# A change to a kernel

A Trainium2 kernel in Tile. Each change is traced through the code before it is run; then its result is given, and at the end why.

## The inputs

From the reference program:

~~~python
kernel_name = 'mk_gnn_preln_d2_gnn_r8_c8a63d'
~~~

The reference program's inputs, by name, type and shape:

~~~text
x: float32 [12500, 128]
src: int32 [400000]
dst: int32 [400000]
edge_type_8: int32 [400000]
edge_weight: float32 [400000]
L0_gnn_W1: float32 [257, 128]
L0_gnn_b1: float32 [128]
L0_gnn_W2: float32 [128, 128]
L0_gnn_b2: float32 [128]
L0_gnn_U1: float32 [256, 128]
L0_gnn_c1: float32 [128]
L0_gnn_U2: float32 [128, 128]
L0_gnn_c2: float32 [128]
L1_gnn_weight: float32 [4, 128, 128]
L1_gnn_w_comp: float32 [8, 4]
L1_gnn_root_weight: float32 [128, 128]
L1_gnn_bias: float32 [128]
~~~

## The kernel

This version passes the check below. Parts that the changes do not touch are left out, as marked.

~~~python
from contextlib import ExitStack
import concourse.bass as bass
import concourse.tile as tile
from concourse import mybir
from concourse.bass import ds
from concourse.masks import make_identity
from concourse._compat import with_exitstack
F32 = mybir.dt.float32
BF16 = mybir.dt.bfloat16
I32 = mybir.dt.int32
AF = mybir.ActivationFunctionType
ALU = mybir.AluOpType
AX = mybir.AxisListType
ET = mybir.EngineType
DRAM = bass.MemoryType.DRAM
PSUM = bass.MemoryType.PSUM
P = 128
D = 128
GT = 3
GE = GT * P
W = 39
KB = 3 * W
KW = KB + 9
QG = 4
CG = 64
CT = CG * GT
PG = 8
NS = 2
S = NS * P
# ... lines 30 to 38 stand in the diff
EPS = 1e-5
def dap(t, offset, ap):
    return bass.AP(tensor=t.tensor, offset=t.offset + offset, ap=ap)
def run_all(gen):
    while True:
        try:
            next(gen)
        except StopIteration as e:
            return e.value
def paced(gen, n):
    while True:
        for _ in range(n):
# ... lines 51 to 55 left out
class Tasks:
    def __init__(self):
        self.items = []
    def add(self, gen):
        self.items.append(gen)
# ... lines 61 to 64 left out
    def drain(self):
        while self.items:
            self.advance()
@with_exitstack
def gnn_kernel(ctx, tc, x, src_t, dst, dst_t, first, etype_t, weight, W1, b1, W2, b2, U1, c1, U2, c2,
               basis, w_comp, root, bias, out):
    nc = tc.nc
    N = x.shape[0]
    E = dst.shape[0]
    T = E // P
# ... lines 75 to 96 stand in the diff
    def window_rows(t, base):
# ... lines 98 to 113 stand in the diff
        return gt
    def load(name, ap, shape, dt=F32):
        t = const.tile(shape, dt, name=name)
        nc.scalar.dma_start(t, ap)
# ... lines 118 to 120 left out
    def load_values(tab, i0, n, top, engines):
        _, vals = nc.values_load_multi_w_load_instructions(
            tab[0:1, i0:i0 + n], engines=engines, min_val=0, max_val=top,
            skip_runtime_bounds_check_because="dst is a node's number, and the rest is clamped on the chip")
        return vals
    def norm_steps(pool, tiles, tag, bufs=None):
        n = len(tiles)
        pc = tiles[0].shape[0]
        st = pool.tile([P, n, 6], F32, name="st" + tag, bufs=bufs)
# ... lines 130 to 132 left out
        y_ = pool.tile([P, n], F32, name="rs" + tag, bufs=bufs)
# ... lines 134 to 144 left out
        nc.vector.tensor_scalar(t.bitcast(I32), v.bitcast(I32), 1, None, op0=ALU.logical_shift_right)
        yield
        nc.vector.tensor_scalar(y.bitcast(I32), t.bitcast(I32), -1.0, float(0x5f3759df), op0=ALU.mult, op1=ALU.add)
        for _ in range(3):
# ... lines 149 to 151 left out
            nc.vector.scalar_tensor_tensor(t, t, -0.5, v, op0=ALU.mult, op1=ALU.mult)
            yield
            nc.vector.scalar_tensor_tensor(y, t, 1.5, y, op0=ALU.add, op1=ALU.mult)
        yield
        nc.vector.scalar_tensor_tensor(nm[:pc], mv[:pc, :, 0], -1.0, y, op0=ALU.mult, op1=ALU.mult)
        return y_, nm
    def norm_relu(h, x_, rs, nm, j):
        pc = x_.shape[0]
        nc.scalar.activation(h, x_, AF.Relu, bias=nm[:pc, j:j + 1], scale=rs[:pc, j:j + 1])
# ... lines 161 to 205 stand in the diff
            di = pre.tile([P, GE + 1], I32, name="di")
            if e0 == 0:
                nc.vector.memset(di[0:1, 0:1], -1)
                nc.sync.dma_start(di[0:1, 1:1 + w], dap(dst, 0, [[w, 1], [1, w]]))
                if qn > 1:
                    nc.sync.dma_start(di[1:qn, :1 + w], dap(dst, GE - 1, [[GE, qn - 1], [1, w + 1]]))
            else:
                nc.sync.dma_start(di[:qn, :1 + w], dap(dst, e0 - 1, [[GE, qn], [1, w + 1]]))
            wf = pre.tile([P, GE], F32, name="wf")
            nc.sync.dma_start(wf[:qn, :w], dap(weight, e0, [[GE, qn], [1, w]]))
# ... lines 216 to 219 left out
            rm = pre.tile([P, 2, GE], BF16, name="rm")
            eq = pre.tile([P, GE], F32, name="eq")
            nc.vector.tensor_scalar(rm[:qn, 0, :w], df[:qn, 1:w + 1], df[:qn, 1:2], None, op0=ALU.subtract)
            yield
            nc.vector.tensor_sub(eq[:qn, :w], df[:qn, 0:w], df[:qn, 1:w + 1])
            lim = pre.tile([P, 2], F32, name="lim")
            nc.vector.tensor_reduce(lim[:qn, 0:1], eq[:qn, :w], axis=AX.X, op=ALU.max)
            yield
            nc.vector.scalar_tensor_tensor(lim[:qn, 1:2], df[:qn, w:w + 1], float(1 - W), df[:qn, 1:2],
                                           op0=ALU.add, op1=ALU.subtract)
            nc.vector.tensor_max(lim[:qn, 0:1], lim[:qn, 0:1], lim[:qn, 1:2])
            nc.vector.tensor_max(worst[:qn, :], worst[:qn, :], lim[:qn, 0:1])
            yield
# ... lines 233 to 254 stand in the diff
        nc.sync.dma_start(bs[:, :gn], dap(first, g0, [[0, P], [1, gn]]))
        if ends:
            nx = pre.tile([P, CT], I32, name="nx")
            nc.sync.dma_start(nx[0:P - 1, :n], dst_t[1:P, t0:t0 + n])
            last = t0 + n == T
            m = n - 1 if last else n
            if last:
                nc.vector.memset(nx[P - 32:P, n - 1:n], N)
                nc.sync.dma_start(nx[P - 32:P - 1, n - 1:n], dst_t[P - 31:P, T - 1:T])
# ... lines 264 to 267 left out
        rel1 = pre.tile([P, CG, GT], F32, name="rel1", bufs=2)
        dt3 = dt.rearrange("p (g j) -> p g j", j=GT)
        for ga, gb, jn in ((0, n // GT, GT), (n // GT, gn, n % GT)):
# ... lines 271 to 280 left out
        re1 = pre.tile([P, CT], F32, name="re1", bufs=2)
# ... lines 282 to 294 left out
    with tc.manual_schedule():
        tasks = Tasks()
        si0 = load_sources(0)
        ident = const.tile([P, P], F32, name="ident")
        make_identity(nc, ident)
        iota1 = const.tile([P, W], F32, name="iota1")
        nc.gpsimd.iota(iota1, pattern=[[1, W]], base=1, channel_multiplier=0,
                       allow_small_or_imprecise_dtypes=True)
        win3 = const.tile([P, W], F32, name="win3")
        nc.gpsimd.iota(win3, pattern=[[3, W]], base=2, channel_multiplier=0,
                       allow_small_or_imprecise_dtypes=True)
# ... lines 306 to 311 stand in the diff
        nc.scalar.dma_start(firsti, first.rearrange("(o g) -> o g", o=1))
        b1c = load("b1c", column(b1), [D, 1])
        c1c = load("c1c", column(c1), [D, 1])
        w2 = load("w2", W2, [D, D])
# ... lines 316 to 319 left out
        vb = load("vb", basis.rearrange("b i o -> i b o"), [D, NB, D])
        wcb = load("wcb", dap(w_comp, 0, [[0, P], [NB, R], [1, NB]]), [P, R, NB])
        Ls = const.tile([KW, NL, D], BF16, name="Ls")
        rows3 = const.tile([3, 5, D], BF16, name="rows3")
# ... lines 324 to 331 stand in the diff
            nc.vector.tensor_scalar(wless, win3, pidx, None, op0=ALU.is_lt)
            nc.vector.reduce_sum(prow, wless, axis=AX.X)
# ... lines 334 to 339 stand in the diff
            nc.vector.tensor_copy(vp[:, 0], vecs)
            nc.vector.tensor_sub(vr[:, 0], vecs, vp[:, 0])
            yield
            nc.vector.tensor_copy(vp[:, 1], vr[:, 0])
# ... lines 344 to 352 left out
            for k in range(3):
                nc.sync.dma_start(Ls[KB + 3 * k:KB + 3 * k + 3, :, :], dap(CV, 0, [[5 * D, 3], [0, NL], [1, D]]))
        with ExitStack() as s0:
            big = s0.enter_context(tc.tile_pool(name="big", bufs=1))
            hT = big.tile([D, N], F32, name="hT")
            def hcols(n0, cols, t):
                return hT[:, n0 + t:n0 + cols:NT]
            chunk_si, chunk_re1, quads, norms, wins, rels = {0: si0}, {}, {}, {}, {}, {}
            st = [dict() for _ in range(G)]
            def prepare(c):
                if c:
# ... lines 364 to 375 stand in the diff
                while b0 < len(chunks):
                    n = BATCHES[min(bi, len(BATCHES) - 1)]
                    cs = list(range(b0, min(len(chunks), b0 + n)))
                    if chunks[cs[-1]][1] < CN and len(cs) > 1:
# ... lines 380 to 387 left out
                def load_x(c):
                    n0, cols = chunks[c]
# ... lines 390 to 397 left out
                def turn(c):
                    n0, cols = chunks[c]
                    pc = cols // NT
                    bi, j = place_of[c]
                    rs, nm = scale[bi]
# ... lines 403 to 408 left out
                def keep(c):
                    n0, cols = chunks[c]
                    nc.vector.tensor_copy(hT[:, n0:n0 + cols].rearrange("d (p t) -> d t p", t=NT),
                                          pts.pop(c)[:, :, :cols // NT])
                def a_rows(c):
                    n0, cols = chunks[c]
                    pas[c] = prop.tile([P, NT, D], F32, name="pa")
                    for t in range(NT):
                        nc.tensor.matmul(pas[c][:cols // NT, t, :], hcols(n0, cols, t), w1a, start=True, stop=True)
                def a_out(c):
                    n0, cols = chunks[c]
                    pc = cols // NT
# ... lines 421 to 450 stand in the diff
                            stage(i - lag, *a)
                for c in range(min(8, len(chunks))):
                    load_x(c)
                nload, nbatch, i, active = min(8, len(chunks)), 0, 0, []
                while i < len(chunks) + 3:
                    if nload < len(chunks) and nload - i < 10:
# ... lines 457 to 461 left out
                    if i >= len(chunks) or place_of[i][0] in scale:
                        pipeline(i, len(chunks), ((1, keep), (2, a_rows), (3, a_out), (0, turn)))
                        i += 1
                    for _ in range(2 * NT):
                        for a in list(active):
                            if next(a, tasks) is tasks:
# ... lines 468 to 477 stand in the diff
            wk = s0.enter_context(tc.tile_pool(name="l0w", bufs=2))
            fl = s0.enter_context(tc.tile_pool(name="l0f", bufs=2))
            pp = s0.enter_context(tc.tile_pool(name="l0p", bufs=2, space=PSUM))
            flush = {}
            def update_loads(k):
                b_sp, = load_values(basei, k, 1, N - S, (ET.SP,))
# ... lines 484 to 490 stand in the diff
                x1, hw = flush.pop(k)
                yield
                zp = pp.tile([D, S], F32, name="fl", bufs=1)
                nc.tensor.matmul(zp, u1a, hw, start=True, stop=False)
                nc.tensor.matmul(zp, u1b, win[:, :S], start=False, stop=True)
                zt = fl.tile([D, S], F32, name="zt")
                nc.scalar.activation(zt, zp, AF.Relu, bias=c1c)
                yield
                yp = pp.tile([P, NS, D], F32, name="fl", bufs=1)
                for t in range(NS):
                    nc.tensor.matmul(yp[:, t, :], ones3[:, :P], rows3[:, 2, :], start=True, stop=False)
                    nc.tensor.matmul(yp[:, t, :], zt[:, t:S:NS], u2, start=False, stop=True)
                nc.vector.tensor_add(x1, x1, yp)
                yield
                rs, nm = yield from paced(norm_steps(fl, [x1[:, t, :] for t in range(NS)], "f"), 4)
                yield
                h2 = fl.tile([P, NS, D], F32, name="h2")
                for t in range(NS):
                    norm_relu(h2[:, t, :], x1[:, t, :], rs, nm, t)
                b_act, = load_values(basei, k, 1, N - S, (ET.Activation,))
# ... lines 511 to 550 stand in the diff
            def direct_rows(g):
                rs, nm = norms[g - g % DB]
                w = gtiles(g) * P
                hd = wk.tile([P, GT, D], F32, name="hd")
                ht = pp.tile([D, GE], F32, name="rt")
                for j in range(gtiles(g)):
                    norm_relu(hd[:, j, :], direct[g][:, j, :], rs, nm, (g % DB) * GT + j)
                    nc.tensor.transpose(ht[:, j * P:(j + 1) * P], hd[:, j, :], ident)
                hs = wk.tile([D, GE], F32, name="hs")
# ... lines 560 to 567 stand in the diff
                w = jn * P
                pre_p = pp.tile([D, GE], F32, name="pre_p")
                if g < kd:
                    nc.tensor.matmul(pre_p[:, :w], w1a, st[g]["hs"][:, :w], start=True, stop=False)
                else:
                    gt = st[g]["gt"]
# ... lines 574 to 580 stand in the diff
                st[g]["hh"] = hh
            def message(g):
                w = gtiles(g) * P
                msg = pp.tile([D, GE], F32, name="msg")
# ... lines 585 to 591 stand in the diff
            def end_rows(g):
                jn = gtiles(g)
                rt = pp.tile([P, GT, D], F32, name="rt")
                for j in range(jn):
                    nc.tensor.matmul(rt[:, j, :], st[g]["run"][:, j * P:(j + 1) * P], ident, is_transpose=True,
                                     start=(j == 0), stop=(j == jn - 1), skip_group_check=True)
                rs = wk.tile([P, GT, D], F32, name="rs_")
                nc.scalar.activation(rs[:, :jn, :], rt[:, :jn, :], AF.Copy)
# ... lines 600 to 610 stand in the diff
                        step, = load_values(stepi, n, 1, S, (ET.Activation,))
# ... lines 612 to 644 stand in the diff
                    end_rows(i - 2)
                if 0 <= i - 1 < G:
                    message(i - 1)
                if 0 <= i - 3 < G:
                    put_ends(i - 3)
                if 0 <= i + 1 < kd:
                    direct_rows(i + 1)
                tasks.advance()
            tasks.drain()
        odd = const.tile([1, 1], I32, name="odd")
        wm = const.tile([1, 1], F32, name="wm")
        with ExitStack() as s1:
            cp = s1.enter_context(tc.tile_pool(name="l1c", bufs=1))
            qp = s1.enter_context(tc.tile_pool(name="l1q", bufs=2))
            fl = s1.enter_context(tc.tile_pool(name="l1f", bufs=2))
            pp = s1.enter_context(tc.tile_pool(name="l1p", bufs=2, space=PSUM))
# ... lines 661 to 668 stand in the diff
                yield
                yield
                for r in range(R):
                    oh = cp.tile([P, CT], F32, name="oh", bufs=2)
                    nc.vector.tensor_scalar(oh[:, :n], ei[:, :n], float(r), None, op0=ALU.is_equal)
                    for b in range(NB):
                        if r == 0:
                            nc.vector.tensor_scalar(co[:, b, :n], oh[:, :n], wcb[:, r, b:b + 1], None, op0=ALU.mult)
                        else:
                            nc.vector.scalar_tensor_tensor(co[:, b, :n], oh[:, :n], wcb[:, r, b:b + 1],
                                                           co[:, b, :n], op0=ALU.mult, op1=ALU.add)
                        if b % 2:
                            yield
                return co
            def prepare(c):
                if c:
                    si = load_sources(c)
                    rel1 = yield from tile_chunk(c, False)
# ... lines 687 to 697 stand in the diff
                sc = qp.tile([P, QG * GT, NB, W], F32, name="sc", bufs=3)
                quads[q] = sc, qp.tile([D, NB, QG, W], F32, name="zz")
                for b in range(NB):
                    nc.vector.tensor_tensor(sc[:, :nt, b, :], oh1[:, :nt, :],
                                            co[:, b, c0:c0 + nt].unsqueeze(2).to_broadcast([P, nt, W]), op=ALU.mult)
# ... lines 703 to 710 stand in the diff
                                     sc[:, k * GT + j].rearrange("p b n -> p (b n)"),
# ... lines 712 to 720 stand in the diff
                    nc.tensor.matmul(ap_[:, :qn, :].rearrange("d g n -> d (g n)"), vb[:, b, :],
# ... lines 722 to 728 stand in the diff
                        step, = load_values(stepi, n, 1, S, (ET.DVE,))
                        wins[n] = next_window(fl, wins[n - 1], step, nc.vector)
                    tasks.add(finish_part(n))
# ... lines 732 to 738 stand in the diff
                hs = fl.tile([P, NS, D], F32, name="hs")
                nc.sync.dma_start(hs, window_rows(H2, b))
                xs = fl.tile([P, NS, D], F32, name="xs")
                nc.sync.dma_start(xs, window_rows(X1, b))
                yield
                yield
                tp = pp.tile([D, NS, P], F32, name="tp", bufs=1)
                for t in range(NS):
                    nc.tensor.transpose(tp[:, t, :], hs[:, t, :], ident)
                ht = fl.tile([D, NS, P], F32, name="ht")
                nc.scalar.activation(ht, tp, AF.Copy)
                flush[k] = ht, xs
            def finish(k):
                while k not in flush:
                    yield
                ht, xs = flush.pop(k)
                op = pp.tile([P, NS, D], F32, name="op", bufs=1)
                for t in range(NS):
                    nc.tensor.matmul(op[:, t, :], wins[k][:, t:S:NS], ident, is_transpose=True,
                                     start=True, stop=False)
                    nc.tensor.matmul(op[:, t, :], ht[:, t, :], rootw, start=False, stop=False)
                    nc.tensor.matmul(op[:, t, :], ones3[:, :P], rows3[:, 3, :], start=False, stop=True)
                ot = fl.tile([P, NS, D], F32, name="ot")
                nc.vector.scalar_tensor_tensor(ot, op, 0.0, xs, op0=ALU.max, op1=ALU.add)
# ... lines 763 to 787 stand in the diff
        dst_r = dst.rearrange("(t p) -> t p", p=P)
        wt_c = weight.rearrange("(t p) -> p t", p=P)
        def fill(pool, v):
            ft = pool.tile([P, NT, D], F32, name="ft")
            nc.vector.memset(ft, v)
            for n0, cols in chunks:
                nc.sync.dma_start(node_rows(G_tab, n0, cols), ft[:cols // NT])
        def load_rows(pool, tab, n0, cols, name):
            t = pool.tile([P, NT, D], F32, name=name)
            nc.sync.dma_start(t[:cols // NT], node_rows(tab, n0, cols))
            return t
        def norm_rows(pool, xs, pc):
            rs, nm = run_all(norm_steps(pool, [xs[:pc, t, :] for t in range(NT)], "g"))
# ... lines 801 to 804 left out
        def turned(pool, psum, xs, pc, name):
            tp = psum.tile([D, NT, P], F32, name="p" + name)
# ... lines 807 to 829 left out
        with tc.tile_pool(name="g0c", bufs=1) as gc, tc.tile_pool(name="g0", bufs=2) as gw, \
                tc.tile_pool(name="g0p", bufs=1, space=PSUM) as gpp:
# ... lines 832 to 835 left out
            with tc.For_i(0, T, 1) as i:
# ... lines 837 to 839 left out
                ga = rows_at(gw, A_tab, sc_, D, F32, "ga")
                gb = rows_at(gw, B_rows, dc, 3 * D, BF16, "gb")
# ... lines 842 to 846 left out
                tp = gpp.tile([P, P], F32, name="tp0")
# ... lines 848 to 868 left out
        with tc.tile_pool(name="g1", bufs=2) as gw, tc.tile_pool(name="g1p", bufs=1, space=PSUM) as gpp:
            for n0, cols in chunks:
                pc = cols // NT
                ag = load_rows(gw, G_tab, n0, cols, "agn")
# ... lines 873 to 891 left out
        with tc.tile_pool(name="g2c", bufs=1) as gc, tc.tile_pool(name="g2", bufs=2) as gw, \
                tc.tile_pool(name="g2p", bufs=1, space=PSUM) as gpp:
            fill(gc, 0.0)
            ri = gc.tile([P, NB, R], F32, name="ri")
            nc.gpsimd.iota(ri, pattern=[[0, NB], [1, R]], base=0, channel_multiplier=0,
                           allow_small_or_imprecise_dtypes=True)
            with tc.For_i(0, T, 1) as i:
# ... lines 899 to 907 left out
                co = gw.tile([P, NB], F32, name="cog")
# ... lines 909 to 926 left out
        with tc.tile_pool(name="g3", bufs=2) as gw, tc.tile_pool(name="g3p", bufs=1, space=PSUM) as gpp:
            for n0, cols in chunks:
                pc = cols // NT
                ag = load_rows(gw, G_tab, n0, cols, "agf")
# ... lines 931 to 943 left out
def kernel(**inputs):
# ... lines 945 to 950 left out
    N = a["x"].shape[0]
# ... lines 952 to 972 left out
~~~

## The check

Each version is built for the chip and then run in the instruction-level simulator with its race detector on. The run must end, and the outputs must be finite and agree with the reference within bounds. A version can fail by a data race, a semaphore race, a deadlock, NaN or inf, wrong values, a read of memory that it has not written, or a refusal by the build. The simulator fills memory that was never written with NaN and refuses most reads of bytes that still belong to an earlier tile. Tile gives a tile its slot at its first write; tiles of one tag take their slots in the order in which the code first writes them, while other ready work may be reordered; a deadlock over slots is found when the kernel is built. The race detector takes semaphore waits and drains, with what follows from them, as order. Queue order serves between TensorE's matmuls and transposes, except in the row-tile case below; on another engine it does not order a compute instruction's write after an earlier compute instruction's read, whatever the distance. It also counts as data races, when nothing orders them, two engines on one PSUM bank and 32-partition quadrant, reads included; two matmuls from different row tiles of one tiling mode into one bank and quadrant; and two Pool instructions in which different Q7 cores both read or both write the same 16 partitions, the cores being counted from each operand's start partition. A wait on an engine's compute instruction covers its earlier compute instructions. Most reads of SBUF or PSUM bytes last written under another tensor's name are refused, padding included.

## Change 1, to the kernel above

~~~diff
--- before.py
+++ after.py
@@ -30,9 +30,11 @@
 SW = S + W
 NT = 4
 CN = NT * P
-KD = 18
+KD = 22
 DB = 6
-GB = 32
+GB = 30
+LO = 4
+GL = 96
 NL = 8
 BATCHES = (2, 3, 4, 4, 4, 4, 4)
 NEG = -1.65e38
@@ -75,22 +77,27 @@
     assert E % P == 0 and N >= S and N % NT == 0
     G = -(-T // GT)
     EP = G * GE
-    NP = -(-G // PG)
-    NQ = -(-G // QG)
-    NCH = -(-G // CG)
+    OFF = -G % PG
+    NP = (G + OFF) // PG
+    NCH = -(-(G + OFF) // CG)
     R, NB = w_comp.shape
-    kd = min(KD, G, CG)
+    def span(size, i):
+        return max(0, i * size - OFF), min(G, (i + 1) * size - OFF)
+    kd = min(KD, span(CG, 0)[1])
+    gl = min(GL, G)
     dram = ctx.enter_context(tc.tile_pool(name="dram", bufs=1, space=DRAM))
     A_tab = dram.tile([N, D], F32, name="A_tab")
     B_tab = dram.tile([(N + W) * 3, D], BF16, name="B_tab")
     X1 = dram.tile([N, D], F32, name="X1")
     H2 = dram.tile([N, D], F32, name="H2")
-    RM = dram.tile([G, 2, GE], BF16, name="RM")
+    RM = dram.tile([2, EP], BF16, name="RM")
     WP = dram.tile([3, EP], BF16, name="WP")
     CV = dram.tile([3, 5, D], BF16, name="CV")
     const = ctx.enter_context(tc.tile_pool(name="const", bufs=1))
     pre = ctx.enter_context(tc.tile_pool(name="pre", bufs=1))
     gp = ctx.enter_context(tc.tile_pool(name="gather", bufs=GB))
+    nlo = min(LO * CN, N)
+    B_lo = dram.tile([(nlo + W) * 3, D], BF16, name="B_lo")
     chunks = [(n0, min(CN, N - n0)) for n0 in range(0, N, CN)]
     def node_rows(t, n0, cols):
         return dap(t, n0 * D, [[NT * D, cols // NT], [D, NT], [1, D]])
@@ -98,16 +105,18 @@
         return t[ds(base, S), :].rearrange("(p t) d -> p t d", t=NS)
     def gtiles(g):
         return min(GT, T - g * GT)
+    def tiles_of(c):
+        g0, g1 = span(CG, c)
+        return g0 * GT, min(T, g1 * GT) - g0 * GT
     def load_sources(c):
-        t0 = c * CT
-        n = min(CT, T - t0)
+        t0, n = tiles_of(c)
         si = pre.tile([P, CT], I32, name="si", bufs=3)
         nc.sync.dma_start(si[:, :n], src_t[:, t0:t0 + n])
         return si
     def gather(tab, si, g):
         gt = gp.tile([P, GT, D], F32, name="gt")
         for j in range(gtiles(g)):
-            t = (g % CG) * GT + j
+            t = (g - span(CG, (g + OFF) // CG)[0]) * GT + j
             nc.gpsimd.indirect_dma_start(
                 out=gt[:, j, :], out_offset=None, in_=tab,
                 in_offset=bass.IndirectOffsetOnAxis(ap=si[:, t:t + 1], axis=0))
@@ -161,45 +170,60 @@
     firsti = const.tile([1, G], I32, name="firsti")
     reli = const.tile([1, G], I32, name="reli")
     basei = const.tile([1, NP], I32, name="basei")
+    lowi = const.tile([1, gl], I32, name="lowi")
     stepi = const.tile([1, NP], I32, name="stepi")
     worst = const.tile([P, 1], F32, name="worst")
-    def window_steps(pool):
-        fb = pool.tile([1, NP], F32, name="fb")
-        sd = pool.tile([1, NP], F32, name="sd")
-        lim = pool.tile([1, 4], F32, name="lims")
-        nc.vector.tensor_scalar(fb, firsti[:, 0:G:PG], float(N - S), 0.0, op0=ALU.min, op1=ALU.max)
+    def window_steps(pool, low):
+        raw = pool.tile([1, NP], F32, name="raw", bufs=1)
+        fb = pool.tile([1, NP], F32, name="fb", bufs=1)
+        sp = pool.tile([1, NP], F32, name="sp", bufs=1)
+        lim = pool.tile([1, 4], F32, name="lims", bufs=1)
+        nc.vector.memset(raw[:, 0:1], 0.0)
+        nc.vector.memset(sp, float(S))
+        if NP > 1:
+            nc.vector.tensor_scalar(raw[:, 1:NP], firsti[:, PG - OFF:G:PG], float(N - S), 0.0, op0=ALU.min, op1=ALU.max)
+        nc.vector.tensor_tensor_scan(fb, sp, raw, 0.0, op0=ALU.add, op1=ALU.min)
+        yield
+        nc.vector.tensor_max(fb, fb, low)
         nc.vector.memset(fb[:, 0:1], 0.0)
         nc.vector.tensor_copy(basei, fb)
-        nc.vector.memset(sd[:, 0:1], 0.0)
+        nc.vector.memset(sp[:, 0:1], 0.0)
         if NP > 1:
-            nc.vector.tensor_sub(sd[:, 1:NP], fb[:, 1:NP], fb[:, 0:NP - 1])
-        nc.vector.tensor_reduce(lim[:, 0:1], sd, axis=AX.X, op=ALU.max)
-        nc.vector.tensor_scalar(lim[:, 0:1], lim[:, 0:1], float(-S), None, op0=ALU.add)
-        nc.vector.tensor_scalar(lim[:, 1:2], fb[:, NP - 1:NP], -1.0, float(N - S), op0=ALU.mult, op1=ALU.add)
-        nc.vector.tensor_max(lim[:, 0:1], lim[:, 0:1], lim[:, 1:2])
-        nc.vector.tensor_max(worst[0:1, :], worst[0:1, :], lim[:, 0:1])
-        nc.vector.tensor_scalar(stepi, sd, 0.0, float(S), op0=ALU.max, op1=ALU.min)
-        for n0 in range(0, NP, CG // PG):
-            n1 = min(NP, n0 + CG // PG)
-            g0, g1 = n0 * PG, min(G, n1 * PG)
-            rel = pool.tile([1, CG], F32, name="rel")
-            for a, b, n, w in ((g0, g0 + (g1 - g0) // PG * PG, n0, PG),
-                               (g0 + (g1 - g0) // PG * PG, g1, n1 - 1, (g1 - g0) % PG)):
-                if b > a and w:
-                    m = (b - a) // w
-                    nc.vector.tensor_tensor(
-                        rel[:, a - g0:b - g0].rearrange("o (n g) -> o n g", g=w),
-                        firsti[:, a:b].rearrange("o (n g) -> o n g", g=w),
-                        fb[:, n:n + m].unsqueeze(2).to_broadcast([1, m, w]), op=ALU.subtract)
-            nc.vector.tensor_reduce(lim[:, 2:3], rel[:, :g1 - g0], axis=AX.X, op=ALU.max)
+            nc.vector.tensor_sub(sp[:, 1:NP], fb[:, 1:NP], fb[:, 0:NP - 1])
+        nc.vector.tensor_scalar(stepi, sp, 0.0, float(S), op0=ALU.max, op1=ALU.min)
+        yield
+        top = nlo if nlo == N else nlo - W
+        nc.vector.tensor_scalar(lowi, firsti[:, :gl], float(top), None, op0=ALU.min)
+        nc.vector.tensor_reduce(lim[:, 0:1], firsti[:, :gl], axis=AX.X, op=ALU.max)
+        nc.vector.scalar_tensor_tensor(worst[0:1, :], lim[:, 0:1], float(-top), worst[0:1, :],
+                                       op0=ALU.add, op1=ALU.max)
+        yield
+        for c in range(NCH):
+            g0, g1 = span(CG, c)
+            rel = pool.tile([1, CG], F32, name="rel", bufs=1)
+            a = g0
+            while a < g1:
+                n = (a + OFF) // PG
+                e = span(PG, n)[1]
+                m = 1 if e - a < PG else (g1 - a) // PG
+                w = (e - a) if e - a < PG else PG
+                nc.vector.tensor_tensor(
+                    rel[:, a - g0:a - g0 + m * w].rearrange("o (n g) -> o n g", g=w),
+                    firsti[:, a:a + m * w].rearrange("o (n g) -> o n g", g=w),
+                    fb[:, n:n + m].unsqueeze(2).to_broadcast([1, m, w]), op=ALU.subtract)
+                a += m * w
+            n = g1 - g0
+            nc.vector.tensor_reduce(lim[:, 2:3], rel[:, :n], axis=AX.X, op=ALU.max)
+            nc.vector.tensor_reduce(lim[:, 3:4], rel[:, :n], axis=AX.X, op=ALU.min)
             nc.vector.scalar_tensor_tensor(worst[0:1, :], lim[:, 2:3], float(-S), worst[0:1, :],
                                            op0=ALU.add, op1=ALU.max)
-            nc.vector.tensor_scalar(reli[:, g0:g1], rel[:, :g1 - g0], 0.0, float(S), op0=ALU.max, op1=ALU.min)
+            nc.vector.scalar_tensor_tensor(worst[0:1, :], lim[:, 3:4], -1.0, worst[0:1, :], op0=ALU.mult, op1=ALU.max)
+            nc.vector.tensor_scalar(reli[:, g0:g1], rel[:, :n], 0.0, float(S), op0=ALU.max, op1=ALU.min)
             yield
     def row_chunk(c):
-        g0 = c * CG
-        gf = min(CG, T // GT - g0)
-        for q0, qn, w in ((g0, gf, GE), (g0 + gf, 1 if (g0 + gf == T // GT and T % GT) else 0, (T % GT) * P)):
+        g0, g1 = span(CG, c)
+        gf = min(g1, T // GT) - g0
+        for q0, qn, w in ((g0, gf, GE), (g0 + gf, 1 if g0 + gf < g1 else 0, (T % GT) * P)):
             if qn <= 0:
                 continue
             e0 = q0 * GE
@@ -233,22 +257,20 @@
             nc.vector.tensor_scalar(eq[:qn, :w], eq[:qn, :w], 0.0, None, op0=ALU.is_equal)
             nc.vector.tensor_scalar(rm[:qn, 1, :w], eq[:qn, :w], 0.5, -2.0 * NEG, op0=ALU.subtract, op1=ALU.mult)
             yield
-            nc.sync.dma_start(dap(RM, q0 * 2 * GE, [[2 * GE, qn], [GE, 2], [1, w]]), rm[:qn, :, :w])
+            nc.sync.dma_start(dap(RM, e0, [[GE, qn], [EP, 2], [1, w]]), rm[:qn, :, :w])
             wp = pre.tile([P, 3, GE], BF16, name="wp")
-            wr = pre.tile([P, 2, GE], F32, name="wr")
             nc.vector.tensor_copy(wp[:qn, 0, :w], wf[:qn, :w])
-            nc.vector.tensor_sub(wr[:qn, 0, :w], wf[:qn, :w], wp[:qn, 0, :w])
-            nc.vector.tensor_copy(wp[:qn, 1, :w], wr[:qn, 0, :w])
-            yield
-            nc.vector.tensor_sub(wr[:qn, 1, :w], wr[:qn, 0, :w], wp[:qn, 1, :w])
-            nc.vector.tensor_copy(wp[:qn, 2, :w], wr[:qn, 1, :w])
+            nc.vector.tensor_sub(wf[:qn, :w], wf[:qn, :w], wp[:qn, 0, :w])
+            nc.vector.tensor_copy(wp[:qn, 1, :w], wf[:qn, :w])
+            yield
+            nc.vector.tensor_sub(wf[:qn, :w], wf[:qn, :w], wp[:qn, 1, :w])
+            nc.vector.tensor_copy(wp[:qn, 2, :w], wf[:qn, :w])
             yield
             nc.sync.dma_start(dap(WP, e0, [[GE, qn], [EP, 3], [1, w]]), wp[:qn, :, :w])
     def tile_chunk(c, ends):
-        t0 = c * CT
-        n = min(CT, T - t0)
-        g0 = c * CG
-        gn = min(CG, G - g0)
+        t0, n = tiles_of(c)
+        g0, g1 = span(CG, c)
+        gn = g1 - g0
         dt = pre.tile([P, CT], I32, name="dt")
         nc.sync.dma_start(dt[:, :n], dst_t[:, t0:t0 + n])
         bs = pre.tile([P, CG], I32, name="bsi")
@@ -306,6 +328,9 @@
         pidx = const.tile([P, 1], F32, name="pidx")
         nc.gpsimd.iota(pidx, pattern=[[0, 1]], base=0, channel_multiplier=1,
                        allow_small_or_imprecise_dtypes=True)
+        low = const.tile([1, NP], F32, name="low")
+        nc.gpsimd.iota(low, pattern=[[S, NP]], base=N - S * NP, channel_multiplier=0,
+                       allow_small_or_imprecise_dtypes=True)
         direct = [gather(x, si0, g) for g in range(kd)]
         w1a = load("w1a", W1[0:D, :], [D, D])
         w1b = load("w1b", W1[D:2 * D, :], [D, D])
@@ -324,8 +349,6 @@
         ones3 = const.tile([3, GE], BF16, name="ones3")
         nc.vector.memset(ones3, 1.0)
         nc.vector.memset(worst, -1.0)
-        zrow = const.tile([P, D], F32, name="zrow")
-        nc.vector.memset(zrow, 0.0)
         wless = const.tile([P, W], F32, name="wless")
         prow = const.tile([P, 1], F32, name="prow")
         def constants(pool):
@@ -334,6 +357,7 @@
             zpad = pool.tile([KB, D], BF16, name="zpad", bufs=1)
             nc.vector.memset(zpad, 0.0)
             nc.sync.dma_start(B_tab[3 * N:3 * (N + W), :], zpad)
+            nc.sync.dma_start(B_lo[3 * nlo:3 * (nlo + W), :], zpad)
             yield
             vp = pool.tile([1, 3, 5, D], BF16, name="vp", bufs=1)
             vr = pool.tile([1, 2, 5, D], F32, name="vr", bufs=1)
@@ -364,12 +388,30 @@
                     chunk_si[c] = load_sources(c)
                 yield from row_chunk(c)
                 chunk_re1[c] = yield from tile_chunk(c, True)
+            def b_steps(c, pool, psum, tag, bufs):
+                n0, cols = chunks[c]
+                pc = cols // NT
+                pb = psum.tile([P, NT, D], F32, name=tag, bufs=bufs)
+                for t in range(NT):
+                    nc.tensor.matmul(pb[:pc, t, :], hcols(n0, cols, t), w1b, start=True, stop=True)
+                yield
+                bs = pool.tile([P, NT, 3, D], BF16, name="bs", bufs=2)
+                br = pool.tile([P, NT, D], F32, name="br", bufs=2)
+                for k in range(2):
+                    s = br if k else pb
+                    nc.scalar.activation(bs[:pc, :, k, :], s[:pc], AF.Copy)
+                    nc.vector.tensor_sub(bs[:pc, :, 2, :] if k else br[:pc], s[:pc], bs[:pc, :, k, :])
+                    yield
+                for tab, keep in ((B_lo, c < LO), (B_tab, True)):
+                    if keep:
+                        nc.sync.dma_start(dap(tab, n0 * 3 * D, [[NT * 3 * D, pc], [1, NT * 3 * D]]),
+                                          bs[:pc].rearrange("p t k d -> p (t k d)"))
             with tc.tile_pool(name="pro", bufs=3) as pro, tc.tile_pool(name="prop", bufs=2, space=PSUM) as prop:
                 vecs = pro.tile([1, 5, D], F32, name="vecs", bufs=1)
                 nc.vector.memset(vecs[:, 4, :], 1.0)
                 for i, v in enumerate((W1[2 * D, :], b2, c2, bias)):
                     nc.scalar.dma_start(vecs[:, i, :], v.rearrange("(o d) -> o d", o=1))
-                xt, scale, place_of, pts, pas, pbs = {}, {}, {}, {}, {}, {}
+                xt, scale, place_of, pts, pas = {}, {}, {}, {}, {}
                 b0 = 0
                 bi = 0
                 batches = []
@@ -421,30 +463,6 @@
                     a_s = pro.tile([P, NT, D], F32, name="a_s")
                     nc.scalar.activation(a_s[:pc], pas.pop(c)[:pc], AF.Copy)
                     nc.sync.dma_start(node_rows(A_tab, n0, cols), a_s[:pc])
-                def b_rows(c):
-                    n0, cols = chunks[c]
-                    pb = prop.tile([P, NT, D], F32, name="pb", bufs=3)
-                    for t in range(NT):
-                        nc.tensor.matmul(pb[:cols // NT, t, :], hcols(n0, cols, t), w1b, start=True, stop=True)
-                    pbs[c] = pb, pro.tile([P, NT, 3, D], BF16, name="bs", bufs=5), \
-                        pro.tile([P, NT, D], F32, name="br", bufs=4)
-                def b_part(c, k):
-                    pc = chunks[c][1] // NT
-                    pb, bs, br = pbs[c]
-                    nc.scalar.activation(bs[:pc, :, k, :], (br if k else pb)[:pc], AF.Copy)
-                def b_left(c, k):
-                    pc = chunks[c][1] // NT
-                    pb, bs, br = pbs[c]
-                    nc.vector.tensor_sub(bs[:pc, :, 2, :] if k else br[:pc], (br if k else pb)[:pc], bs[:pc, :, k, :])
-                def b_out(c):
-                    n0, cols = chunks[c]
-                    pc = cols // NT
-                    nc.sync.dma_start(dap(B_tab, n0 * 3 * D, [[NT * 3 * D, pc], [1, NT * 3 * D]]),
-                                      pbs.pop(c)[1][:pc].rearrange("p t k d -> p (t k d)"))
-                def clear_rows(c):
-                    n0, cols = chunks[c]
-                    nc.scalar.dma_start(node_rows(H2, n0, cols),
-                                        zrow[:cols // NT].unsqueeze(1).to_broadcast([cols // NT, NT, D]))
                 def pipeline(i, n, stages):
                     for lag, stage, *a in stages:
                         if 0 <= i - lag < n:
@@ -468,10 +486,9 @@
                                 active.remove(a)
                 tasks.add(constants(pro))
                 tasks.add(prepare(0))
-                tasks.add(window_steps(const))
-                for i in range(len(chunks) + 4):
-                    pipeline(i, len(chunks), ((0, b_rows), (0, clear_rows), (3, b_part, 1), (1, b_part, 0), (4, b_left, 1),
-                                              (2, b_left, 0), (4, b_out)))
+                tasks.add(window_steps(pro, low))
+                for c in range(min(LO, len(chunks))):
+                    tasks.add(b_steps(c, pro, prop, "pb", 2))
                     tasks.advance()
                 tasks.drain()
             qp = s0.enter_context(tc.tile_pool(name="l0q", bufs=3))
@@ -484,7 +501,7 @@
                 x1 = fl.tile([P, NS, D], F32, name="x1")
                 nc.sync.dma_start(x1, window_rows(x, b_sp))
                 b_act, = load_values(basei, k, 1, N - S, (ET.Activation,))
-                hw = fl.tile([D, S], F32, name="hw")
+                hw = fl.tile([D, S], F32, name="hw", bufs=1)
                 nc.scalar.activation(hw, hT[:, ds(b_act, S)], AF.Copy)
                 flush[k] = x1, hw
             def update(k, win):
@@ -511,40 +528,37 @@
                 nc.scalar.dma_start(window_rows(H2, b_act), h2)
                 nc.scalar.dma_start(window_rows(X1, b_act), x1)
             def quad_rows(q):
-                q0 = q * QG
-                qn = min(QG, G - q0)
-                ne = min(E, (q0 + qn) * GE) - q0 * GE
-                nf = ne // GE
-                rmq = qp.tile([P, QG, 2, GE], BF16, name="rmq")
-                if nf:
-                    nc.sync.dma_start(rmq[:, :nf].rearrange("p g k e -> p (g k e)"),
-                                      dap(RM, q0 * 2 * GE, [[0, P], [1, nf * 2 * GE]]))
-                if nf < qn:
-                    w = ne - nf * GE
-                    nc.sync.dma_start(rmq[:, nf, :, :w], dap(RM, (q0 + nf) * 2 * GE, [[0, P], [GE, 2], [1, w]]))
+                q0, q1 = span(QG, q)
+                qn = q1 - q0
+                ne = min(E, q1 * GE) - q0 * GE
+                mq = qp.tile([P, QG, GE], BF16, name="mq")
+                nc.sync.dma_start(mq.rearrange("p g e -> p (g e)")[:, :ne], dap(RM, EP + q0 * GE, [[0, P], [1, ne]]))
+                rlq = qp.tile([KB, QG, GE], BF16, name="rlq", bufs=2)
+                nc.sync.dma_start(rlq.rearrange("p g e -> p (g e)")[:, :ne], dap(RM, q0 * GE, [[0, KB], [1, ne]]))
                 rq = qp.tile([KW, QG, GE], BF16, name="rq")
                 rqf = rq.rearrange("k g e -> k (g e)")
                 for k in range(3):
                     nc.sync.dma_start(rqf[KB + 3 * k:KB + 3 * k + 3, :ne],
                                       dap(WP, k * EP + q0 * GE, [[0, 3], [1, ne]]))
-                quads[q] = rmq, rq, load_values(firsti, q0, qn, N - 1, (ET.SP,))
+                lo = q1 <= gl
+                quads[q] = q0, mq, rq, rlq, load_values(lowi if lo else firsti, q0, qn, nlo if lo else N - 1, (ET.SP,)), lo
             def quad_masks(q):
-                q0 = q * QG
-                qn = min(QG, G - q0)
-                ne = min(E, (q0 + qn) * GE) - q0 * GE
-                nf = ne // GE
+                q0, mq, rq, rlq, base, lo = quads[q]
+                q1 = span(QG, q)[1]
+                ne = min(E, q1 * GE) - q0 * GE
                 nt = ne // P
-                c0 = (q0 % CG) * GT
-                rmq, rq, base = quads[q]
-                for ga, gb, w in ((0, nf, GE), (nf, qn, ne - nf * GE)):
-                    if gb > ga and w:
-                        nc.vector.tensor_scalar(rq[:KB, ga:gb, :w], rmq[:KB, ga:gb, 0, :w], prow[:KB, :], None,
-                                                op0=ALU.is_equal)
+                nc.vector.tensor_scalar(rq.rearrange("k g e -> k (g e)")[:KB, :ne],
+                                        rlq.rearrange("k g e -> k (g e)")[:, :ne], prow[:KB, :], None,
+                                        op0=ALU.is_equal)
                 sel = qp.tile([P, QG * GT, W], F32, name="sel")
-                re1 = chunk_re1[q0 // CG]
+                c = (q0 + OFF) // CG
+                c0 = (q0 - span(CG, c)[0]) * GT
+                re1 = chunk_re1[c]
                 nc.vector.tensor_tensor(sel[:, :nt, :], re1[:, c0:c0 + nt].unsqueeze(2).to_broadcast([P, nt, W]),
                                         iota1.unsqueeze(1).to_broadcast([P, nt, W]), op=ALU.is_equal)
-                quads[q] = rmq, rq, base, sel
+                quads[q] = q0, mq, rq, sel, base, lo
+            def quad_of(g):
+                return quads[(g + OFF) // QG]
             def direct_norm(g):
                 dn = [direct[i][:, j, :] for i in range(g, min(g + DB, kd)) for j in range(gtiles(i))]
                 norms[g] = yield from paced(norm_steps(wk, dn, "d%d" % len(dn), bufs=4), 6)
@@ -560,8 +574,9 @@
                 nc.vector.tensor_copy(hs[:, :w], ht[:, :w])
                 st[g]["hs"] = hs
             def target_rows(g):
-                base = quads[g // QG][2][g % QG]
-                nc.sync.dma_start(Ls[0:KB, g % NL, :], B_tab.rearrange("(n k) d -> n (k d)", k=3)[ds(base, W), :]
+                q0, _, _, _, base, lo = quad_of(g)
+                tab = B_lo if lo else B_tab
+                nc.sync.dma_start(Ls[0:KB, g % NL, :], tab.rearrange("(n k) d -> n (k d)", k=3)[ds(base[g - q0], W), :]
                                   .rearrange("n (k d) -> (n k) d", k=3))
             def edge_sum(g):
                 jn = gtiles(g)
@@ -574,7 +589,7 @@
                     for j in range(jn):
                         nc.tensor.matmul(pre_p[:, j * P:(j + 1) * P], gt[:, j, :], ident, is_transpose=True,
                                          start=(j == 0), stop=False, skip_group_check=True)
-                nc.tensor.matmul(pre_p[:, :w], Ls[:, g % NL, :], quads[g // QG][1][:, g % QG, :w],
+                nc.tensor.matmul(pre_p[:, :w], Ls[:, g % NL, :], quad_of(g)[2][:, g - quad_of(g)[0], :w],
                                  start=False, stop=True, skip_group_check=g >= kd)
                 hh = wk.tile([D, GE], F32, name="hh")
                 nc.scalar.activation(hh[:, :w], pre_p[:, :w], AF.Relu, bias=b1c)
@@ -585,7 +600,7 @@
                 nc.tensor.matmul(msg[:, :w], rows3[:, 1, :], ones3[:, :w], start=True, stop=False)
                 nc.tensor.matmul(msg[:, :w], w2, st[g]["hh"][:, :w], start=False, stop=True)
                 run = wk.tile([D, GE], F32, name="run")
-                nc.vector.tensor_tensor_scan(run[:, :w], quads[g // QG][0][:, g % QG, 1, :w], msg[:, :w],
+                nc.vector.tensor_tensor_scan(run[:, :w], quad_of(g)[1][:, g - quad_of(g)[0], :w], msg[:, :w],
                                              NEG if g == 0 else st[g - 1]["run"][:, GE - 1:GE],
                                              op0=ALU.min, op1=ALU.max)
                 st[g]["run"] = run
@@ -600,11 +615,13 @@
                 st[g]["rs"] = rs
             def put_ends(g):
                 jn = gtiles(g)
-                q, k = divmod(g, QG)
-                n, o = divmod(g, PG)
-                if k == 0:
-                    rels[q] = load_values(reli, g, min(QG, G - g), S, (ET.Activation,))
-                if o == 0:
+                q0, _, _, sel, _, _ = quad_of(g)
+                q1 = span(QG, (g + OFF) // QG)[1]
+                n = (g + OFF) // PG
+                n0, n1 = span(PG, n)
+                if g == q0:
+                    rels[0] = load_values(reli, q0, q1 - q0, S, (ET.Activation,))
+                if g == n0:
                     if n == 0:
                         wins[0] = next_window(fl, None, None, None)
                     else:
@@ -612,33 +629,37 @@
                         wins[n] = next_window(fl, wins[n - 1], step, nc.scalar)
                 ag = pp.tile([D, W], F32, name="ag", bufs=1)
                 for j in range(jn):
-                    nc.tensor.matmul(ag, st[g]["rs"][:, j, :], quads[q][3][:, k * GT + j, :],
+                    nc.tensor.matmul(ag, st[g]["rs"][:, j, :], sel[:, (g - q0) * GT + j, :],
                                      start=(j == 0), stop=(j == jn - 1))
-                nc.scalar.activation(wins[n][:, ds(rels[q][k], W)], ag, AF.Copy)
-                if o == 2 or (g == G - 1 and o < 2):
+                nc.scalar.activation(wins[n][:, ds(rels[0][g - q0], W)], ag, AF.Copy)
+                if g == min(n0 + 2, n1 - 1):
                     update_loads(n)
-                if o == PG - 1 or g == G - 1:
+                if g == n1 - 1:
                     tasks.add(update(n, wins[n]))
             l1first = {}
             def l1_prepare():
                 l1first["si"] = load_sources(0)
                 l1first["rel1"] = yield from tile_chunk(0, False)
+            later = list(range(LO, len(chunks)))
             for i in range(-14, G + 3):
-                c, o = divmod(i + 48, CG)
+                v = i + OFF
+                c, o = divmod(v + 48, CG)
                 if o == 0 and 0 < c < NCH:
                     tasks.add(prepare(c))
                 if i == max(0, G - 30):
                     tasks.add(l1_prepare())
-                if (i + 6) % QG == 0 and 0 <= i + 6 < G:
-                    quad_rows((i + 6) // QG)
-                if (i + 2) % QG == 0 and 0 <= i + 2 < G:
-                    quad_masks((i + 2) // QG)
+                for lag, stage in ((6, quad_rows), (2, quad_masks)):
+                    g = i + lag
+                    if 0 <= g < G and (g == 0 or (g + OFF) % QG == 0):
+                        stage((g + OFF) // QG)
                 if 0 <= i + 4 < G:
                     target_rows(i + 4)
+                if later and (i >= GL - 12 or (i >= kd and i % 3 == 0)):
+                    tasks.add(b_steps(later.pop(0), fl, pp, "fl", 1))
                 if (i + 12) % DB == 0 and 0 <= i + 12 < kd:
                     tasks.add(direct_norm(i + 12))
                 if kd <= i < G:
-                    st[i]["gt"] = gather(A_tab, chunk_si[i // CG], i)
+                    st[i]["gt"] = gather(A_tab, chunk_si[v // CG], i)
                 if 0 <= i < G:
                     edge_sum(i)
                 if 0 <= i - 2 < G:
@@ -661,8 +682,7 @@
             chunk, quads, wins, flush = {}, {}, {}, {}
             st = [None] * G
             def coefs(c):
-                t0 = c * CT
-                n = min(CT, T - t0)
+                t0, n = tiles_of(c)
                 ei = cp.tile([P, CT], I32, name="ei")
                 nc.sync.dma_start(ei[:, :n], etype_t[:, t0:t0 + n])
                 co = cp.tile([P, NB, CT], F32, name="co", bufs=2)
@@ -687,11 +707,16 @@
                 else:
                     si, rel1 = l1first["si"], l1first["rel1"]
                 chunk[c] = si, rel1, (yield from coefs(c))
+            cuts = [0] + [g for g in range(1, G) if (g + OFF) % QG == 0] + [g for g in (G - 2, G - 1) if g > 0] + [G]
+            cuts = sorted(set(cuts))
+            quad_at = {a: (a, b) for a, b in zip(cuts, cuts[1:])}
+            quad_of = {g: q for q in quad_at.values() for g in range(*q)}
             def quad_sums(q):
-                q0 = q * QG
-                nt = min(T, (q0 + QG) * GT) - q0 * GT
-                c0 = (q0 % CG) * GT
-                si, rel1, co = chunk[q0 // CG]
+                q0, q1 = q
+                nt = min(T, q1 * GT) - q0 * GT
+                c = (q0 + OFF) // CG
+                c0 = (q0 - span(CG, c)[0]) * GT
+                si, rel1, co = chunk[c]
                 oh1 = qp.tile([P, QG * GT, W], F32, name="oh1")
                 nc.vector.tensor_tensor(oh1[:, :nt, :], rel1[:, c0:c0 + nt].unsqueeze(2).to_broadcast([P, nt, W]),
                                         iota1.unsqueeze(1).to_broadcast([P, nt, W]), op=ALU.is_equal)
@@ -703,8 +728,8 @@
                     yield
             def edge_part(g):
                 jn = gtiles(g)
-                q, k = divmod(g, QG)
-                sc, zz = quads[q]
+                k = g - quad_of[g][0]
+                sc, zz = quads[quad_of[g]]
                 zp = pp.tile([D, NB, W], F32, name="zp1")
                 for j in range(jn):
                     nc.tensor.matmul(zp.rearrange("d b n -> d (b n)"), st[g][:, j, :],
@@ -712,9 +737,10 @@
                                      start=(j == 0), stop=(j == jn - 1))
                 nc.scalar.activation(zz[:, :, k, :], zp, AF.Copy)
             def add_quad(q):
-                q0 = q * QG
-                qn = min(QG, G - q0)
-                n = q0 // PG
+                q0, q1 = q
+                qn = q1 - q0
+                n = (q0 + OFF) // PG
+                n0, n1 = span(PG, n)
                 sc, zz = quads.pop(q)
                 ap_ = pp.tile([D, QG, W], F32, name="ap_")
                 for b in range(NB):
@@ -722,7 +748,7 @@
                                      zz[:, b, :qn, :].rearrange("d g n -> d (g n)"),
                                      start=(b == 0), stop=(b == NB - 1))
                 rel = load_values(reli, q0, qn, S, (ET.DVE,))
-                if q0 % PG == 0:
+                if q0 == n0:
                     if n == 0:
                         wins[n] = next_window(fl, None, None, None)
                     else:
@@ -732,7 +758,7 @@
                 for k in range(qn):
                     a = wins[n][:, ds(rel[k], W)]
                     nc.vector.tensor_add(a, a, ap_[:, k, :])
-                if q0 + qn == min(G, (n + 1) * PG):
+                if q1 == n1:
                     tasks.add(finish(n))
             def finish_part(k):
                 b, = load_values(basei, k, 1, N - S, (ET.SP,))
@@ -763,25 +789,30 @@
                 yield
                 b, = load_values(basei, k, 1, N - S, (ET.SP,))
                 nc.sync.dma_start(window_rows(out, b), ot)
-            ready = prepare(0)
-            run_all(ready)
+            def judge():
+                wt = pp.tile([1, P], F32, name="tp", bufs=1)
+                nc.tensor.transpose(wt, worst, ident)
+                nc.vector.tensor_reduce(wm, wt, axis=AX.X, op=ALU.max)
+                nc.vector.tensor_scalar(odd, wm, 0.0, None, op0=ALU.is_gt)
+                yield
+            run_all(prepare(0))
             for i in range(-4, G + 1):
-                c, o = divmod(i + 40, CG)
+                v = i + OFF
+                c, o = divmod(v + 40, CG)
                 if o == 0 and 0 < c < NCH:
                     tasks.add(prepare(c))
-                if (i + 4) % QG == 0 and 0 <= i + 4 < G:
-                    tasks.add(quad_sums((i + 4) // QG))
+                if i == min(20, G - 1):
+                    tasks.add(judge())
+                for g in ([i + 4] if i > -4 else [0]):
+                    if g in quad_at:
+                        tasks.add(quad_sums(quad_at[g]))
                 if 0 <= i < G:
-                    st[i] = gather(H2, chunk[i // CG][0], i)
+                    st[i] = gather(H2, chunk[v // CG][0], i)
                     edge_part(i)
-                if 0 < i <= G and (i % QG == 0 or i == G):
-                    add_quad((i - 1) // QG)
+                if i > 0 and (i == G or i in quad_at):
+                    add_quad(quad_of[i - 1])
                 tasks.advance()
             tasks.drain()
-            wt = pp.tile([1, P], F32, name="tp", bufs=1)
-            nc.tensor.transpose(wt, worst, ident)
-            nc.vector.tensor_reduce(wm, wt, axis=AX.X, op=ALU.max)
-            nc.vector.tensor_scalar(odd, wm, 0.0, None, op0=ALU.is_gt)
     def general():
         G_tab = dram.tile([N, D], F32, name="G_tab")
         B_rows = B_tab.rearrange("(n k) d -> n (k d)", k=3)
~~~

### Trace

1. The diff, in order.
 - Constants: `KD` 22, `GB` 30, new `LO`, `GL`.
 - Groups are shifted by `OFF` through `span`; RM becomes `[2, EP]`; new DRAM `B_lo`; `tiles_of`; gather index.
 - `window_steps(pool, low)` uses a scan, a floor `low`, and new `lowi`; the step limit in `worst` goes.
 - `row_chunk`, `tile_chunk`: new bounds, `wr` dropped.
 - `zrow` and `clear_rows` go; `b_steps` replaces `b_rows` to `b_out`, with PSUM tag "pb" (2 slots) in the prologue and tag "fl" (1 slot) in the layer-0 loop.
 - `hw` gets one slot; `rmq` splits into `mq` and `rlq`; `quads` tuples change; `target_rows` picks `B_lo` or `B_tab`; `put_ends` follows `span`.
 - Layer 1: `cuts`, `quad_at`, and `judge` moved to i = 20.

2. `OFF = -G % PG` makes G + OFF a multiple of 8. `firsti[:, PG - OFF:G:PG]` covers G + OFF - 8 positions in steps of 8, which is NP - 1 elements, equal to `raw[:, 1:NP]`. For OFF = 5, `span(PG, 0)` = (0, 3) and `span(PG, 1)` = (3, 11). With OFF = 5, `span(QG, 0)` is empty, but g = 0 calls stage (0 + 5)//4 = 1, which is (0, 3). The indices close.

3. Who writes H2 once `clear_rows` is gone? The scan gives fb[n] = min(fb[n-1] + 256, raw[n]), and fb[0] = 0. `low[NP-1]` = N - S, and low rises by S, so steps stay at most 256 and the last base is N - S, provided N <= S*NP. The windows of `update` then cover every row of H2 and X1. If the floor exceeds a group's first node, `lim[:, 3:4]` times -1 raises `worst`. N is 12500 and, with G = 1042, NP is 131, so N <= S*NP = 33536 holds.

4. `lowi` and `B_lo`. `B_lo` holds nlo + W rows; chunks 0 to 3 write 2048 rows, `zpad` the last 39. `lowi` is at most nlo - W, or N when nlo = N, and both reads end inside. A larger first node sets `worst` above 0.

5. `B_tab` read before it is written? The first quad with q1 > 96 starts at g of 93 to 96, so `target_rows` reads it from i of 89 to 92. Late chunks are added at i = 24, 27, ... 81 and from 84 at every i; each writes on its fourth advance. By i = 88 all 21 late chunks (25 chunks less `LO`) are stored, ahead of the first read. This closes for moderate N.

6. Slots of `qp` (3). `mq` of quad q0 is written at i = q0 - 6; the quad three earlier was last read at i = q0 - 8. `sel` is written at q0 - 2, and its third predecessor ends at q0 - 6. `rlq` (2): its predecessor by two is read at q0 - 10. All close. `hw` (1): `update(k)` multiplies it at i = n1 + 3, and `update_loads(k + 1)` writes at n1 + 5. It closes.

7. Gather slots: 22 direct tiles in 30, all turned by i = 21, before the gather at i = 22. It closes.

8. PSUM in the loop: rt 2, pre_p 2, msg 2, ag 1, fl 1 make 8 banks. The `b_steps` tile is 4*128*4 = 2048 bytes, one bank, so the space is unchanged. SBUF: `fl` gains 2*3072 + 2*2048 = 10240 bytes; `hw` returns 1024, gather 3072, `wr` 3072, and `rmq` to `mq`/`rlq` 18432 - 15360 = 3072. The growth is small; the total cannot be formed.

9. Is the single slot of "fl" held across a yield? `update` writes and consumes `zp` within one step, and `yp` likewise: `nc.vector.tensor_add(x1, x1, yp)` precedes the yield. `b_steps` differs: its matmuls write `pb`, then `yield`, and only the next advance issues `nc.scalar.activation(bs...)` and `nc.vector.tensor_sub(br...)`, which read `pb`.

10. Can `update` write the tag in between? `update(n)` is added by `put_ends(i - 3)` at iteration U with U - 3 = n1 - 1, so U = 8m - OFF + 2. Advance U pops, advance U+1 runs `zp`, advance U+2 runs `yp`. A `b_steps` added at U+1 stands behind `update` in `items`. The body of `advance` is left out; the order of the list is taken.
 - advance U+1: `zp` matmuls, `zt`; then `pb` matmuls.
 - advance U+2: `yp` matmuls, DVE `x1 + yp`; then ACT `bs`, DVE `br` from `pb`.
 The `yp` matmul needs the slot that `pb` holds until `br` is done. On DVE the add that waits for `yp` stands before `br`.

11. Does such a U+1 occur? U+1 = 8m - OFF + 3 must be a multiple of 3 from 24 on, while `later` is not empty. With OFF = 0 the value 27 fits; any 24 consecutive iterations hold one, so eight late chunks suffice for any OFF. A `b_steps` added at U stands before `update` and reads `pb` at advance U+1 ahead of `zp`; that place closes. Consecutive `b_steps` close too, the older one reading first.

12. Could reordering save it? `br` depends only on `pb` and `bs`, so a scheduler free to lift it over the add would break the circle. The body stands under `with tc.manual_schedule():`, and the lags in the code suggest that each engine keeps the order written. In that case the cycle is PE `yp` on DVE `br`, DVE `br` behind the add, the add on PE `yp`. The Trainium skill's PSUM page describes the VectorE queue as strict FIFO, so the chip does not lift it either.

13. Layer 1. The last aligned quad (G-4, G) is cut into (G-4, G-2), (G-2, G-1), (G-1, G). `sc` (3 slots) of the last is written in advance G-5, after `edge_part(G - 5)` read the tile three earlier. It closes. `judge` writes, reads and frees "tp" in one step, after all `row_chunk` and `window_steps` updates of `worst`.

14. New operands: the scan, the int32 reduce to fp32 and the iota on Pool into SBUF are legal. The RM store has three dims with its partitions in dim 0.

15. Weighing: indices, table coverage and SBUF slots close. The one fault found is the single-slot tag "fl" held over a yield while `update` rewrites it, a circle of PE and DVE if the written order is kept. It rests on the manual order and on the hidden `advance`. The forecast is a slot deadlock found by the build.

Verdict before the run: it deadlocks (chance of passing: 44 in 100).

### Result

The version deadlocked.

~~~text
DeadlockException: Deadlock detected!
Tile fl_4029 (needed by I-4030, InstMatmult from kernel.py::518) is waiting for a slot of tag 'fl' (without tag= or offset=, a tile's tag is its name) of pool 'l0p' (bufs=1); all of that tag's slots are held by fl_3990.
Tile gt_5629 (needed by I-5632, InstDMACopy from kernel.py::120) is waiting for a slot of tag 'gt' (without tag= or offset=, a tile's tag is its name) of pool 'gather' (bufs=30); all of that tag's slots are held by gt_4040, gt_4116, gt_4160, gt_4211, gt_4251, gt_4312, gt_4358, gt_4414, gt_4460, gt_4538, gt_4578, gt_4631, gt_4673, gt_4730, gt_4778, gt_4836, gt_4878, gt_4958, gt_5000, gt_5049, gt_5093, gt_5152, gt_5196, gt_5256, gt_5300, gt_5376, gt_5420, gt_5471, gt_5517, gt_5578.
If the tiles on a line above must be live at the same time, raise bufs= for their tag or give some of them another tag.
  line 1000, in kernel: with _tile.TileContext(nc) as tc:
~~~

## Trying a fix

Steps 9 to 12 found it: fl_4029 is `yp`, its ones3 matmul I-4030 on line 518, and fl_3990 is `pb`, kept over the `yield`. The gt_5629 line is a consequence: its holders, from gt_4040 on, await the stopped PE. Reading `pb` before yielding frees the slot.

~~~diff
--- before.py
+++ after.py
@@ -395,5 +395,4 @@
                 for t in range(NT):
                     nc.tensor.matmul(pb[:pc, t, :], hcols(n0, cols, t), w1b, start=True, stop=True)
-                yield
                 bs = pool.tile([P, NT, 3, D], BF16, name="bs", bufs=2)
                 br = pool.tile([P, NT, D], F32, name="br", bufs=2)
~~~

Matmuls, the first ACT copy and the DVE subtraction now stand in one step, so every user of the single slot releases it before the next user in written order. `bs` and `br` keep two slots, since the older task stores first, and B_tab is written an advance earlier. No space is added. Left at risk are the untested layer-1 cuts, the `B_lo` and `lowi` bounds and values that the deadlock hid. Chance of passing: 75 in 100.

The patched version passed the check.

The run confirms that the deadlock is gone and that no second fault stood behind it for these inputs; the patched version was not run on a chip. The patch cures the fault for the check. It gives up only the pause between the `pb` matmuls and their first readers, in the prologue too, and keeps the late chunks in the layer-0 loop.

## Why change 1 failed

The deciding rule comes from the check: a tile gets its slot at its first write, and when all of its tag's slots are held, one of them must be freed by uses that do not depend on the tile waiting for it; otherwise the build finds a deadlock over slots. Before the change `pb` lived only in the prologue, in pool `prop` with three slots of its own, and tag "fl" of `l0p` served only `zp` and `yp`, each read before the next `yield`.

On a chip. The build stops while the instructions are being ordered, so no program exists and nothing reaches a chip.

The trace in hindsight. The forecast was right. Steps 9 and 10 decided it, and both hold: the waiter is the `yp` matmul, as step 10 has it. The recounts hold: 8 PSUM banks, 21 late chunks stored by i = 88, 10240 bytes added in `fl`, and U+1 = 27 for OFF = 0. Step 10 took the list order in `advance`, whose body is left out, and step 12 inferred that the written order is kept; the deadlock fits both. The pass of the patched version gives no sign, for these inputs, of the troubles left open in steps 5 and 8 (late `B_tab` rows, SBUF total). The trace named no second fault, and none showed.

To carry over. When a generator task shares a tag with few slots with another task, check, under the interleaving that the task list gives, that no read which must free a slot depends on the tile waiting for it, be it through data or by standing behind a dependent instruction in the kept order of its engine. To write and last read each tile between the same two yields, and before the next tile of the tag is written, is a simple way to ensure this, but it is not required: the `b_steps` added at U in step 11 holds `pb` over a yield and closes.
